# A change to a kernel

A Trainium2 kernel in raw Bass. Each change is traced through the code before it is run; then its result is given, and at the end why.

## The inputs

From the reference program:

~~~python
kernel_name = 'mk_seq_preln_d4_jaxref_r8_fb8ea1'
~~~

The reference program's inputs, by name, type and shape:

~~~text
L0_attn_x: float32 [4, 1024, 128]
L0_attn_W_Q: float32 [128, 128]
L0_attn_W_K: float32 [128, 128]
L0_attn_W_V: float32 [128, 128]
L0_attn_W_O: float32 [128, 128]
L0_ffn_w_gate: float32 [128, 8]
L0_ffn_w_expert: float32 [128, 128]
L0_ffn_b_expert: float32 [128]
L1_attn_qkv_w: float32 [3072, 128]
L1_attn_z_w: float32 [1024, 128]
L1_attn_b_w: float32 [8, 128]
L1_attn_a_w: float32 [8, 128]
L1_attn_conv_w: float32 [3072, 1, 4]
L1_attn_dt_bias: float32 [8]
L1_attn_A_log: float32 [8]
L1_attn_norm_w: float32 [128]
L1_attn_out_w: float32 [128, 1024]
L1_ffn_Wqkv: float32 [6, 128, 3072]
L1_ffn_q_scale: float32 [6, 64]
L1_ffn_k_scale: float32 [6, 64]
L1_ffn_Wo: float32 [6, 1024, 128]
L1_ffn_ln_g: float32 [6, 128]
L1_ffn_ln_b: float32 [6, 128]
L1_ffn_W1: float32 [6, 128, 682]
L1_ffn_b1: float32 [6, 682]
L1_ffn_W2: float32 [6, 341, 128]
L1_ffn_b2: float32 [6, 128]
L2_ffn_gate_w: float32 [8, 128]
L2_ffn_w1: float32 [8, 256, 128]
L2_ffn_w2: float32 [8, 128, 256]
L2_ffn_w3: float32 [8, 256, 128]
L3_attn_Wq: float32 [128, 128]
L3_attn_Wk: float32 [128, 128]
L3_attn_Wv: float32 [128, 128]
L3_attn_Wb: float32 [128, 4]
L3_attn_conv_q_w: float32 [128, 4]
L3_attn_conv_k_w: float32 [128, 4]
L3_attn_conv_v_w: float32 [128, 4]
L3_attn_local_w: float32 [128, 7]
L3_attn_mid_w: float32 [128, 25]
L3_attn_r_w1: float32 [184, 368]
L3_attn_r_b1: float32 [368]
L3_attn_r_w2: float32 [368, 16]
L3_attn_r_b2: float32 [16]
L3_attn_mix_w: float32 [4, 32]
L3_attn_onorm_w: float32 [32]
L3_attn_Wo: float32 [128, 128]
L3_ffn_router_w: float32 [8, 128]
L3_ffn_router_b: float32 [8]
L3_ffn_expert_w: float32 [8, 128, 128]
L3_ffn_expert_b: float32 [8, 128]
~~~

## The kernel

This version passes the check below. Parts that the changes do not touch are left out, as marked.

~~~python
from contextlib import ExitStack
import numpy as np
import concourse.bass as bass
from concourse import mybir
F32 = mybir.dt.float32
U32 = mybir.dt.uint32
ACT = mybir.ActivationFunctionType
ALU = mybir.AluOpType
AX = mybir.AxisListType
ds = bass.ds
P = 128
BATCH = 4
BLOCKS = 8
TILES = BATCH * BLOCKS
SEQ = BLOCKS * P
# ... lines 16 to 26 left out
    def sb(self, name, shape, dt=F32):
        return self.ctx.enter_context(self.nc.sbuf_tensor(f"{self.name}_{name}", shape, dt))
# ... lines 29 to 41 left out
class Constants:
    def __init__(self, table):
        self.all = table
        (self.ident, self.ones, self.upto, self.after, self.strict, self.neg_upper,
# ... lines 46 to 58 left out
def spread(ap, n):
    return ap.unsqueeze(2).broadcast_to([ap.shape[0], ap.shape[1], n])
# ... lines 61 to 71 left out
def layernorm_stage(nc, X, XN, XNT, c):
    NGROUPS = TILES // LN_GROUP
    with Stage(nc, f"ln{nc.next_id()}") as st:
# ... lines 75 to 79 left out
        with nc.Block(no_gpsimd_drain=True) as block:
            @block.vector
            def _(v):
                def measure(g):
# ... lines 84 to 91 left out
                    r = slice(g * LN_GROUP, (g + 1) * LN_GROUP)
                    v.tensor_scalar(var[:, r], mv[:, r, 1], LN_EPS, None, ALU.add).then_inc(s["var_ready"], 1)
                def normalize(g):
                    r = slice(g * LN_GROUP, (g + 1) * LN_GROUP)
# ... lines 96 to 110 left out
            def _(a):
                for g in range(NGROUPS):
                    r = slice(g * LN_GROUP, (g + 1) * LN_GROUP)
# ... lines 114 to 149 left out
            @block.vector
            def _(v):
                for n, (dst, src) in enumerate(pairs):
                    a, b = src.shape
                    v.wait_ge(s["turned_ready"], n + 1)
                    v.tensor_copy(dst, turned[0:b, n % 4, 0:a]).then_inc(s["copied"], 1)
                v.wait_ge(s["copied"], len(pairs))
        st.end_step()
HEADS0 = 16
HD0 = P // HEADS0
HG = 4
ROWS = P // HG
NGRP = HEADS0 // HG
# ... lines 163 to 173 stand in the diff
        self.slot_a, self.slot_v, self.ring_a, self.ring_v = [], [], [], []
        for n in range(4):
            self.add_slot(("qkv", 0, n), "av")
        self.add_slot(("q", 0), "a")
        self.add_slot(("k", 0), "a")
# ... lines 179 to 207 stand in the diff
        self.slot[key] = len(self.slot_a)
        self.slot_a.append((self.slot_a[-1] if self.slot_a else 0) + ("a" in readers))
        self.slot_v.append((self.slot_v[-1] if self.slot_v else 0) + ("v" in readers))
    def add_ring(self, key, reader):
        self.ring[key] = len(self.ring_a)
        self.ring_a.append((self.ring_a[-1] if self.ring_a else 0) + (reader == "a"))
        self.ring_v.append((self.ring_v[-1] if self.ring_v else 0) + (reader == "v"))
    def ring_read_a(self, key):
        return self.ring_a[self.ring[key]]
    def ring_read_v(self, key):
        return self.ring_v[self.ring[key]]
    def slot_read_a(self, key):
        return self.slot_a[self.slot[key]]
    def slot_read_v(self, key):
        return self.slot_v[self.slot[key]]
WEIGH_HEADS = ((2, 3), (0, 1))
def l0_attention_stage(nc, X, XN, XNT, c, W_Q, W_K, W_V, W_O, alibi):
    with Stage(nc, "a0") as outer:
# ... lines 226 to 228 left out
        Qtok = outer.sb("Qtok", [P, 2, BLOCKS, HEADS0, ROWS])
        Ktok = XN.rearrange("p t (h r) -> p (t h) r", r=ROWS).rearrange("p (t h) r -> p t h r", h=HEADS0)
        Vaug = outer.sb("Vaug", [P, 2, BLOCKS, HEADS0, ROWS])
        slopes = outer.sb("slopes", [P, BLOCKS, HEADS0])
        pv = outer.ps("pv")
        with Stage(nc, "a0c") as st:
            s = st.sems("loaded q_zeroed zeroed")
            with nc.Block(no_gpsimd_drain=True) as block:
# ... lines 237 to 240 left out
                def _(g):
                    g.memset(Qtok[:], 0.0).then_inc(s["q_zeroed"], 1)
                    g.wait_ge(s["q_zeroed"], 1)
                    g.memset(Qtok[:, :, :, :, SLOPE_ROW:SLOPE_ROW + 1], 1.0).then_inc(s["q_zeroed"], 1)
                    g.memset(Qtok[:, :, :, :, MAX_ROW:MAX_ROW + 1], HEADROOM).then_inc(s["q_zeroed"], 1)
                    g.wait_ge(s["q_zeroed"], 3)
                @block.vector
                def _(v):
                    v.memset(Ktok, 0.0)
                    v.memset(Vaug[:], 0.0)
                    v.memset(pv[:], 0.0)
                    v.tensor_scalar(WT[:, 0, :], WT[:, 0, :], HD0 ** -0.5, None, ALU.mult).then_inc(s["zeroed"], 1)
                    v.wait_ge(s["zeroed"], 1)
                    v.memset(Ktok[:, :, :, MAX_ROW:MAX_ROW + 1], 1.0)
                    v.memset(Vaug[:, :, :, :, HD0:HD0 + 1], 1.0)
                    v.wait_ge(s["loaded"], 16)
                    v.tensor_copy(Ktok[:, :, :, SLOPE_ROW], slopes[:]).then_inc(s["zeroed"], 1)
                    v.wait_ge(s["zeroed"], 2)
            st.end_step()
        with Stage(nc, "a0h") as st:
            causal_heads(nc, st, X, XNT, c, WT, WOT, Qtok, Ktok, Vaug, pv)
def causal_heads(nc, st, X, XNT, c, WT, WOT, Qtok, Ktok, Vaug, pv):
    plan = HeadPlan()
    QT = st.sb("QT", [P, 2, SEQ])
# ... lines 265 to 271 stand in the diff
    OT = st.sb("OT", [P, 2, 512])
    slots = st.ps("slots", (P, 4, 512))
    ring = st.ps("ring", (P, 3, 512))
    s = st.sems("slot_full slot_a slot_v ring_full ring_a ring_v weighed sums_out max_done masked "
                "diagonal rsum_done max_reset")
    def slot_of(key):
        n = plan.slot[key] % 2
        return slots[:, 2 * n:2 * n + 2, :]
    def ring_of(key):
        return ring[:, plan.ring[key] % 3, :]
    def heads_of(g, j0, n):
        return slice(g * HG + j0, g * HG + j0 + n)
    with nc.Block(no_gpsimd_drain=True) as block:
        @block.tensor
        def _(pe):
            def take_slot(key):
                i = plan.slot[key]
                if i >= 2:
                    if plan.slot_a[i - 2]:
                        pe.wait_ge(s["slot_a"], plan.slot_a[i - 2])
                    if plan.slot_v[i - 2]:
                        pe.wait_ge(s["slot_v"], plan.slot_v[i - 2])
                return slot_of(key)
            def take_ring(key):
                i = plan.ring[key]
                if i >= 3:
                    if plan.ring_a[i - 3]:
                        pe.wait_ge(s["ring_a"], plan.ring_a[i - 3])
                    if plan.ring_v[i - 3]:
                        pe.wait_ge(s["ring_v"], plan.ring_v[i - 3])
                return ring_of(key)
            def project(b, n):
                o = take_slot(("qkv", b, n))
                for k in range(2):
                    at = (b * BLOCKS + 2 * n + k) * P
                    last = pe.matmul(o[:, k, 0:3 * P], XNT[:, at:at + P], WT[:].rearrange("p w n -> p (w n)"),
                                     start=True, stop=True)
                last.then_inc(s["slot_full"], 1)
            def turn(n, tok, key):
                o = take_slot(key)
                for t in range(BLOCKS):
# ... lines 313 to 360 stand in the diff
                    last = pe.transpose(o[:, t * P:(t + 1) * P],
                                        Qtok[:, n // NGRP % 2, 4 * k + t, heads_of(n % NGRP, 0, HG), :]
                                        .rearrange("p h r -> p (h r)"), c.ident)
                last.then_inc(s["ring_full"], 1)
            def turn_sums(n, k):
                o = take_ring(("o", n, k))
                pe.wait_ge(s["sums_out"], 2 * n + k + 1)
                for t in range(4):
                    last = pe.transpose(o[:, t * P:(t + 1) * P], sums[:, k, t * P:(t + 1) * P], c.ident)
                last.then_inc(s["ring_full"], 1)
            def turn_mixed(b, k):
                o = take_ring(("ot", b, k))
                pe.wait_ge(s["ring_v"], plan.ring_read_v(("o", b * NGRP + NGRP - 1, k)))
                for t in range(4):
                    last = pe.transpose(o[:, t * P:(t + 1) * P], O[:, b % 2, 4 * k + t, :], c.ident)
                last.then_inc(s["ring_full"], 1)
            def output(b, k):
                o = take_ring(("out", b, k))
                pe.wait_ge(s["ring_a"], plan.ring_read_a(("ot", b, k)))
                for t in range(4):
                    last = pe.matmul(o[:, t * P:(t + 1) * P], OT[:, k, t * P:(t + 1) * P], WOT[:], start=True, stop=True)
# ... lines 382 to 420 stand in the diff
        def _(a):
            def split(b, n):
                key = ("qkv", b, n)
                a.wait_ge(s["slot_full"], plan.slot[key] + 1)
                for w, tok in enumerate((Qtok[:, b % 2], Ktok, Vaug[:, b % 2])):
                    last = a.activation(tok[:, 2 * n, :, 0:HD0],
                                        slot_of(key)[:, 0, w * P:(w + 1) * P].rearrange("p (h d) -> p h d", d=HD0),
                                        ACT.Copy)
                last.then_inc(s["slot_a"], 1)
            def keep(key, to):
                a.wait_ge(s["slot_full"], plan.slot[key] + 1)
                a.activation(to, slot_of(key).rearrange("p k n -> p (k n)"), ACT.Copy).then_inc(s["slot_a"], 1)
            def keep_set(n):
# ... lines 434 to 441 stand in the diff
                    for j in WEIGH_HEADS[half]:
                        key = ("weigh", n, r, j)
                        a.wait_ge(s["ring_full"], plan.ring[key] + 1)
                        a.activation(E[:, m % 3, j, 0:w], ring_of(key)[:, 0:w], ACT.Exp).then_inc(s["ring_a"], 1)
            def take_sums(n, k):
                a.wait_ge(s["weighed"], n * ROUNDS0 + CHUNK_END[k] + 1)
                a.activation(sums[:, k, :], pv[:], ACT.Copy).then_inc(s["sums_out"], 1)
            def keep_ring(key, to):
                a.wait_ge(s["ring_full"], plan.ring[key] + 1)
                a.activation(to, ring_of(key), ACT.Copy).then_inc(s["ring_a"], 1)
            for n in range(4):
                split(0, n)
# ... lines 454 to 493 stand in the diff
                v.wait_ge(s["slot_full"], plan.slot[key] + 1)
                for w, tok in enumerate((Qtok[:, b % 2], Ktok, Vaug[:, b % 2])):
# ... lines 496 to 526 stand in the diff
                o = ring_of(key).rearrange("p (t h d) -> p t h d", t=4, h=HG)
                count["rsum"] += 1
                v.reciprocal(rsum[:], o[:, :, :, HD0]).then_inc(s["rsum_done"], 1)
                v.wait_ge(s["rsum_done"], count["rsum"])
                g = n % NGRP
                v.tensor_tensor(O[:, n // NGRP % 2, 4 * k:4 * k + 4, g * HG * HD0:(g + 1) * HG * HD0]
                                .rearrange("p t (h d) -> p t h d", d=HD0), o[:, :, :, 0:HD0],
                                rsum[:].unsqueeze(3).broadcast_to([P, 4, HG, HD0]), ALU.mult).then_inc(s["ring_v"], 1)
            def add_output(b, k):
                key = ("out", b, k)
                v.wait_ge(s["ring_full"], plan.ring[key] + 1)
                mine = X[:, b * BLOCKS + 4 * k:b * BLOCKS + 4 * k + 4, :]
                v.tensor_tensor(mine, ring_of(key).rearrange("p (t d) -> p t d", t=4), mine,
                                ALU.add).then_inc(s["ring_v"], 1)
            for n in range(4):
# ... lines 542 to 556 stand in the diff
    st.end_step()
EXPERTS = 8
CAPACITY = 100
def l0_ffn_stage(nc, X, XNT, c, w_gate, w_expert, b_expert):
    with Stage(nc, "f0") as outer:
        wg = outer.sb("wg", [P, EXPERTS])
        we = outer.sb("we", [P, P])
        bias = outer.sb("bias", [1, P])
        seen = outer.sb("seen", [P, EXPERTS])
        with Stage(nc, "f0w") as st:
            s = st.sems("loaded")
            with nc.Block(no_gpsimd_drain=True) as block:
                @block.sync
# ... lines 570 to 578 left out
        with Stage(nc, "f0s") as st:
# ... lines 580 to 582 left out
            at = st.sb("at", [P, G, 8], U32)
# ... lines 584 to 588 left out
            add = st.sb("add", [P, EXPERTS])
# ... lines 590 to 593 left out
            with nc.Fori(0, TILES // G) as i:
                with nc.Block(no_gpsimd_drain=True) as block:
# ... lines 596 to 618 left out
                    def _(v):
# ... lines 620 to 625 left out
                        v.tensor_tensor(ex[:], lg[:], top[:, :, 0:1].broadcast_to([P, G, EXPERTS]),
                                        ALU.subtract).then_inc(s["shifted"], 1)
                        for j in range(G):
                            last = v.max_index(at[:, j, :], top[:, j, :], lg[:, j, :])
                        step(last)
                        step(v.tensor_copy(atf[:], at[:]))
# ... lines 632 to 635 left out
                        step(v.tensor_reduce(total[:], ex[:], AX.X, ALU.add))
# ... lines 637 to 640 left out
                        v.tensor_reduce(keep[:], kept[:], AX.X, ALU.add)
                        step(v.tensor_reduce(add[:], choice[:].rearrange("p j e -> p e j"), AX.X, ALU.add))
# ... lines 643 to 656 left out
def l1_gates_stage(nc, XNT, c, a_b_wT, dt_row, alog_row, g_all, beta_all):
    H = HEADS1
    with Stage(nc, "g1") as outer:
# ... lines 660 to 677 left out
        with Stage(nc, "g1s") as st:
# ... lines 679 to 683 left out
            with nc.Fori(0, TILES // G) as i:
                with nc.Block(no_gpsimd_drain=True) as block:
# ... lines 686 to 705 left out
                    def _(v):
# ... lines 707 to 715 left out
                        v.tensor_tensor(g_all[:, ds(i * G, G), :], relu[:], rate[:].broadcast_to([P, G, H]),
# ... lines 717 to 719 left out
def l1_attention_stage(nc, X, XNT, c, d):
    H = HEADS1
    xnt4 = XNT[:].rearrange("p (b s) -> p b s", b=BATCH)
    with Stage(nc, "a1") as outer:
# ... lines 724 to 727 left out
        rows = outer.sb("rows", [1, 2 * H + P])
        norm_w = outer.sb("norm_w", [P, 1, P])
        masks = outer.sb("masks", [P, len(LEVELS), P])
        with Stage(nc, "a1c") as st:
            pn = st.ps("pn", (P, P))
            s = st.sems("loaded row_ready done")
            with nc.Block(no_gpsimd_drain=True) as block:
                @block.sync
                def _(sp):
                    sp.dma_start(rows[:, 0:H], d["L1_attn_dt_bias"].rearrange("(a d) -> a d", a=1)).then_inc(s["loaded"], 16)
                    sp.dma_start(rows[:, H:2 * H], d["L1_attn_A_log"].rearrange("(a d) -> a d", a=1)).then_inc(s["loaded"], 16)
                    sp.dma_start(rows[:, 2 * H:], d["L1_attn_norm_w"].rearrange("(a d) -> a d", a=1)).then_inc(s["loaded"], 16)
# ... lines 740 to 742 left out
                def _(pe):
                    pe.wait_ge(s["loaded"], 64)
                    pe.matmul(pn[:], c.ones[0:1, :], rows[:, 2 * H:], start=True, stop=True).then_inc(s["row_ready"], 1)
# ... lines 746 to 751 left out
        l1_gates_stage(nc, XNT, c, abT, rows[:, 0:H], rows[:, H:2 * H], g_all, beta_all)
# ... lines 753 to 791 left out
def delta_chunk_steps(nc, st, X, xnt4, c, wT, taps, S, hist, gh, bh, masks, norm_w):
# ... lines 793 to 796 left out
    ga, E, Eincl, Estrict = (st.sb(n, four) for n in ("ga", "E", "Eincl", "Estrict"))
# ... lines 798 to 809 left out
    def pipeline_step(block, k, chained, prepare=None, recur=None):
# ... lines 811 to 908 left out
        def _(a):
# ... lines 910 to 917 left out
            if prepare is not None:
# ... lines 919 to 921 left out
                for at, n in enumerate((1, 0, 2)):
# ... lines 923 to 930 left out
                a.activation(E[:], bank[4][:], ACT.Exp).then_inc(s["E_ready"], 1)
# ... lines 932 to 950 left out
        def _(g):
# ... lines 952 to 956 left out
            if prepare is not None:
# ... lines 958 to 963 left out
                g.tensor_tensor(Estrict[:], E[:], c.strict.unsqueeze(1).broadcast_to(four), ALU.mult).then_inc(s["strict_ready"], 1)
                g.wait_ge(s["N_ready"], k + 1)
                for n in range(K):
                    g.tensor_tensor(Nlev[:, n], N[:], masks[:, n:n + 1, :].broadcast_to(four), ALU.mult).then_inc(s["Nlev_ready"], 1)
                    if n == 2:
                        g.tensor_tensor(Eincl[:], E[:], c.upto.unsqueeze(1).broadcast_to(four), ALU.mult).then_inc(s["incl_ready"], 1)
# ... lines 970 to 973 left out
        def _(v):
            step = Chain(v, s["chain"])
            step.n = chained[0]
            def convolve(at, n):
                v.wait_ge(s["raw_copied"], 3 * k + at + 1)
# ... lines 979 to 985 left out
            if prepare is not None:
# ... lines 987 to 994 left out
                v.tensor_tensor(ga[:], c.after.unsqueeze(1).broadcast_to(four), spread(gcol[:], P), ALU.mult).then_inc(s["ga_ready"], 1)
# ... lines 996 to 1019 left out
            if recur is not None:
# ... lines 1021 to 1023 left out
                step(v.tensor_reduce(msq[:], osq[:], AX.X, ALU.add))
# ... lines 1025 to 1044 left out
            if prepare is not None:
                idn = c.ident.unsqueeze(1).broadcast_to(four)
# ... lines 1047 to 1051 left out
                for n in range(1, K):
# ... lines 1053 to 1061 left out
                    if n == 2:
# ... lines 1063 to 1066 left out
                        v.tensor_tensor(gatez[:, w], gatez[:, w], norm_w[:].broadcast_to(four),
# ... lines 1068 to 1099 left out
HDW = 64
INNER = HEADSW * HDW
WINDOW = 32
KEYS = WINDOW + P
HALFW = P // 2
# ... lines 1105 to 1110 left out
def l1_ffn_stage(nc, X, padded, XNT, c, d):
    Y = padded[:, 1:TILES + 1, :]
    with Stage(nc, "w") as outer:
# ... lines 1114 to 1136 left out
        with nc.Fori(0, DEPTH) as l:
            with Stage(nc, "wl") as st:
# ... lines 1139 to 1141 left out
                with nc.Block(no_gpsimd_drain=True) as block:
                    @block.sync
                    def _(sp):
# ... lines 1145 to 1152 left out
                        for n, (k0, k1) in enumerate(PIECES):
                            loads.append((w2[0:k1 - k0, n, :], d["L1_ffn_W2"][ds(l, 1), k0:k1, :].rearrange("a p n -> (a p) n")))
                            for half in range(2):
                                loads.append((b1[0:k1 - k0, half, n:n + 1],
                                              d["L1_ffn_b1"][ds(l, 1), half * UNITS + k0:half * UNITS + k1]
# ... lines 1158 to 1167 left out
                    def _(v):
# ... lines 1169 to 1171 left out
                        for n in range(2):
                            v.tensor_tensor(scaled[:, 2 * n], rope[:, 2 * n],
                                            qks[:, n:n + 1, :].broadcast_to([P, BLOCKS + 1, HDW]), ALU.mult)
                            for k in range(2):
                                o, p = k * 32, 32 - k * 32
                                v.tensor_tensor(scaled[:, 2 * n + 1, :, o:o + 32], rope[:, 2 * n + 1, :, o:o + 32],
                                                qks[:, n:n + 1, p:p + 32].broadcast_to([P, BLOCKS + 1, 32]), ALU.mult)
# ... lines 1179 to 1191 left out
def window_attention_steps(nc, st, Y, XNT, c, scaled, band, has_prev, shifts, wqkv, wo):
    H = HEADSW
# ... lines 1194 to 1199 left out
    rot, part = (XNT[:, n * 2 * INNER:(n + 1) * 2 * INNER].rearrange("p (n h d) -> p n h d", n=2, d=HDW)
# ... lines 1201 to 1225 left out
    def pipeline_step(block, k, u, project=None, score=None, attend=None):
        w = 1 - u
        @block.gpsimd
        def _(g):
# ... lines 1230 to 1235 left out
            if score is not None:
# ... lines 1237 to 1239 left out
                g.tensor_tensor(kT[:, w, :, 0:WINDOW], kT[:, u, :, P:KEYS],
                                has_prev[:, 1, ds(project[1], 1)].unsqueeze(2).broadcast_to([P, H // 2, WINDOW]),
                                ALU.mult).then_inc(s["kT_kept"], 1)
            if project is not None:
                for n, done in enumerate(("q_rot", "k_sum")):
                    g.wait_ge(s["part_ready"], 2 * k + n + 1)
                    g.tensor_tensor(rot[:, n], rot[:, n], part[:, n], ALU.add).then_inc(s[done], 1)
            if score is not None:
# ... lines 1248 to 1265 left out
        def _(a):
# ... lines 1267 to 1300 left out
            if score is not None:
# ... lines 1302 to 1305 left out
            if score is not None:
# ... lines 1307 to 1318 left out
            if score is not None:
# ... lines 1320 to 1328 left out
        def _(pe):
            def scores(n):
                hs = groups[n]
                m = len(hs) // 2
                if k >= 1 or n >= 1:
                    pe.wait_ge(s["sc_ready"], NG * k + n)
                for h in hs:
                    bank, at = (h - hs[0]) // m, (h - hs[0]) % m * KEYS
                    last = pe.matmul(scored[:, bank, at:at + KEYS], qT[:, u, h, :], kT[:, u, h // 2, :],
# ... lines 1338 to 1344 left out
            def turn(n, first, done):
                for i in range(H // 2):
                    last = pe.transpose(front[:, first + i // 4, (i % 4) * P:(i % 4 + 1) * P],
                                        rot[:, n, 2 * i:2 * i + 2, :].rearrange("p h d -> p (h d)"), c.ident)
                last.then_inc(s[done], 1)
# ... lines 1350 to 1363 left out
            if score is not None:
# ... lines 1365 to 1382 left out
            if score is not None:
# ... lines 1384 to 1410 left out
            if score is not None:
                scores(2)
            if project is not None:
# ... lines 1414 to 1416 left out
                turn(0, 2, "qT_ps")
# ... lines 1418 to 1423 left out
            if project is not None:
                pe.wait_ge(s["k_rot"], k + 1)
                pe.wait_ge(s["v_ready"], k + 1)
                turn(1, 0, "kT_ps")
# ... lines 1428 to 1433 left out
        def _(v):
            def masked_max(n):
                hs = groups[n]
                m = len(hs) // 2
# ... lines 1438 to 1440 left out
                at = hs[0]
                v.tensor_tensor(sc[:, at:at + 2 * m, :].rearrange("p (k a) x -> p k a x", k=2),
                                scored[:, :, 0:m * KEYS].rearrange("p k (a x) -> p k a x", a=m),
                                band[:, ds(score[1], 1), :].unsqueeze(2).broadcast_to([P, 2, m, KEYS]),
                                ALU.add).then_inc(s["sc_ready"], 1)
                v.wait_ge(s["sc_ready"], NG * k + n + 1)
                v.tensor_reduce(smax[:, at:at + 2 * m], sc[:, at:at + 2 * m, :], AX.X, ALU.max).then_inc(s["max_ready"], 1)
                v.wait_ge(s["max_ready"], NG * k + n + 1)
                v.scalar_tensor_tensor(out=bias[:, at:at + 2 * m], in0=smax[:, at:at + 2 * m], scalar=-1.0,
                                       in1=rnorm[:, u, 0, at:at + 2 * m], op0=ALU.mult, op1=ALU.mult).then_inc(s["bias_ready"], 1)
            def rotate(n, ready):
                src = front[:, 2 * n:2 * n + 2, :].rearrange("p k (h d) -> p (k h) d", d=HDW)
                cos = scaled[:, 2 * n, ds(project[1], 1), :].broadcast_to([P, H, HDW])
# ... lines 1454 to 1459 left out
                for i in range(2):
                    p0, p1 = i * 32, 32 - i * 32
                    last = v.tensor_tensor(part[:, n, :, p0:p0 + 32], src[:, :, p1:p1 + 32],
                                           sin[:, :, p0:p0 + 32].broadcast_to([P, H, 32]), ALU.mult)
# ... lines 1464 to 1467 left out
            if score is not None:
# ... lines 1469 to 1477 left out
            if project is not None:
                if k >= 1:
                    v.wait_ge(s["rnorm_ready"], 3 * k)
                v.tensor_reduce(norm[:].rearrange("p n h -> p (n h)"), sq[:].rearrange("p n h d -> p (n h) d"),
                                AX.X, ALU.add).then_inc(s["norm_in"], 1)
            if score is not None:
# ... lines 1484 to 1499 left out
            if score is not None:
# ... lines 1501 to 1528 left out
    with nc.Fori(0, BATCH) as b:
        with nc.Fori(0, BLOCKS // STEPS) as i:
            with nc.Block(no_gpsimd_drain=True) as block:
                for k in range(STEPS):
                    place = i * STEPS + k
                    at = b * BLOCKS + place
                    pipeline_step(block, k, k % 2, project=(at + 1, place + 1), score=(at, place), attend=at - 1)
# ... lines 1536 to 1539 left out
def geglu_steps(nc, st, Y, c, shifts, w1, w2, b1, gb):
# ... lines 1541 to 1552 left out
    with nc.Block(no_gpsimd_drain=True) as block:
        def tiles_of(i):
            return slice(i * G, (i + 1) * G)
# ... lines 1556 to 1585 left out
        def _(pe):
            def shift(i):
# ... lines 1588 to 1590 left out
                rows = xf[:, :, HALFW:P]
                pe.matmul(rows, shifts[:, 0, :], Y[:, tiles_of(i), HALFW:P], start=True, stop=False)
                if i % PER_BATCH == 0:
                    pe.matmul(rows[:, 1:G, :], shifts[:, 1, :], Y[:, t0:t0 + G - 1, HALFW:P], start=False, stop=True)
                else:
                    pe.matmul(rows, shifts[:, 1, :], Y[:, t0 - 1:t0 + G - 1, HALFW:P], start=False, stop=True)
                pe.matmul(xf[:, :, 0:HALFW], c.ident, Y[:, tiles_of(i), 0:HALFW], start=True,
                          stop=True).then_inc(s["shifted"], 1)
            def turn(i):
                pe.wait_ge(s["xn_ready"], i + 1)
                if i >= 1:
                    pe.wait_ge(s["xnT_ready"], i)
                for j in range(G):
                    last = pe.transpose(xnp[:, j * P:(j + 1) * P], xn[:, j, :], c.ident)
                last.then_inc(s["xn_ps"], 1)
# ... lines 1606 to 1627 left out
            turn(0)
            shift(1)
            pe.wait_ge(s["ones_set"], 1)
            for i in range(GROUPS):
# ... lines 1632 to 1639 left out
                if i + 1 < GROUPS:
                    turn(i + 1)
# ... lines 1642 to 1698 left out
def l2_attention_stage(nc, X, XN, XNT, c):
    with Stage(nc, "a2") as st:
# ... lines 1701 to 1704 left out
        diag = st.sb("diag", [P, BLOCKS, P])
# ... lines 1706 to 1708 left out
        E = st.sb("E", [P, BLOCKS, SEQ])
# ... lines 1710 to 1714 left out
        with nc.Fori(0, BATCH) as b:
            with nc.Block(no_gpsimd_drain=True) as block:
                @block.scalar
                def _(a):
# ... lines 1719 to 1723 left out
                    for t in range(BLOCKS):
                        a.wait_ge(s["sim_ready"], t + 1)
                        a.activation(E[:, t, :], sim[:, t % 2, :], ACT.Exp).then_inc(s["exps"], 1)
# ... lines 1727 to 1731 left out
                def _(v):
# ... lines 1733 to 1735 left out
                    v.tensor_reduce(norm2[:], squares[:], AX.X, ALU.add).then_inc(s["norm2_ready"], 1)
# ... lines 1737 to 1739 left out
                    for t in range(BLOCKS):
                        last = v.tensor_scalar(diag[:, t, :], c.ident, rnorm[:, t:t + 1], None, ALU.mult)
# ... lines 1742 to 1762 left out
                def _(pe):
                    pe.wait_ge(s["diag_ready"], 1)
                    for t in range(BLOCKS):
                        last = pe.matmul(wide[:, 0, t * P:(t + 1) * P], c.ones, diag[:, t, :], start=True, stop=True)
# ... lines 1767 to 1778 left out
                    for t in range(BLOCKS):
                        if t >= 2:
                            pe.wait_ge(s["out_used"], t - 1)
                        for k in range(BLOCKS):
                            last = pe.matmul(out[:, t % 2, 0:P + 1], E[:, k, t * P:(t + 1) * P], xv[:, k, :],
# ... lines 1784 to 1788 left out
def l2_ffn_stage(nc, X, XNT, c, gate_w, w1, w2, w3):
    with Stage(nc, "f2") as outer:
# ... lines 1791 to 1801 left out
        with Stage(nc, "f2s") as st:
# ... lines 1803 to 1808 left out
            at = st.sb("at", [P, G, 8], U32)
# ... lines 1810 to 1821 left out
            with nc.Fori(0, TILES // G) as i:
                with nc.Block(no_gpsimd_drain=True) as block:
# ... lines 1824 to 1862 left out
                    def _(v):
# ... lines 1864 to 1869 left out
                        for j in range(G):
                            last = v.max_index(at[:, j, :], top[:, j, :], lg[:, j, :])
                        step(last)
                        v.tensor_scalar(size[:], lg[:], -1.0, None, ALU.mult)
                        step(v.tensor_copy(atf[:], at[:]))
# ... lines 1875 to 1879 left out
                        for ex, lim, k in ((ex1, lim1, 0), (ex2, lim2, 1)):
                            t = top[:, :, k:k + 1].broadcast_to([P, G, EXPERTS])
                            step(v.tensor_tensor(lim[:], size[:], t, ALU.max))
                            step(v.tensor_tensor(gap[:], t, lg[:], ALU.subtract))
                            step(v.scalar_tensor_tensor(out=lim[:], in0=lim[:], scalar=2 * JITTER, in1=gap[:],
                                                        op0=ALU.mult, op1=ALU.is_ge))
# ... lines 1886 to 1895 left out
                        v.tensor_reduce(total[:, 0, :], ex1[:], AX.X, ALU.add)
                        step(v.tensor_reduce(total[:, 1, :], ex2[:], AX.X, ALU.add))
# ... lines 1898 to 1947 left out
def l3_paths_stage(nc, outer, XNT, c, d, outs):
# ... lines 1949 to 1956 left out
    qk = outer.sb("qk", [P, 2, SEQ])
# ... lines 1958 to 1979 left out
    with nc.Fori(0, BATCH) as b:
        with Stage(nc, "a3p") as st:
            rawp = st.ps("rawp", (P, 3, SEQ))
            s = st.sems("raw_ready raw_copied conv_ready th_ready silu_ready done chain")
            with nc.Block(no_gpsimd_drain=True) as block:
# ... lines 1985 to 2002 left out
                def _(v):
# ... lines 2004 to 2016 left out
                    for n, dst in enumerate((qk[:, 0, :], qk[:, 1, :], vh[:, MID - 1:])):
# ... lines 2018 to 2025 left out
        with Stage(nc, "a3d") as st:
            l3_chunk_steps(nc, st, XNT, c, b, wb, masks, qk, vh, lm, S, outs)
def l3_chunk_steps(nc, st, XNT, c, b, wb, masks, qk, vh, lm, S, outs):
# ... lines 2029 to 2031 left out
    xs, q, k0, kn, kn_tok, q2, k2, R, u = (st.sb(n, [P, P]) for n in
                                           ("xs", "q", "k0", "kn", "kn_tok", "q2", "k2", "R", "u"))
# ... lines 2034 to 2044 left out
    def head(h):
        return slice(h * HD3, (h + 1) * HD3)
    with nc.Fori(0, BLOCKS) as ch:
        with nc.Block(no_gpsimd_drain=True) as block:
            @block.gpsimd
            def _(g):
                g.tensor_copy(k0[:], qk[:, 1, ds(ch * P, P)])
                g.tensor_copy(q[:], qk[:, 0, ds(ch * P, P)]).then_inc(s["q_ready"], 1)
# ... lines 2053 to 2056 left out
                for k in range(K):
                    g.tensor_tensor(Nlev[:, k], N[:], masks[:, k:k + 1, :].broadcast_to(four), ALU.mult).then_inc(s["Nlev_ready"], 1)
            @block.scalar
            def _(a):
                a.wait_ge(s["q_ready"], 1)
                a.activation(k2[:], k0[:], ACT.Square)
                a.activation(q2[:], q[:], ACT.Square).then_inc(s["sq_ready"], 1)
# ... lines 2064 to 2075 left out
            def _(pe):
                def heads_of(out, lhs, rhs, sem):
                    for h in range(HEADS3):
                        last = pe.matmul(out[:, h, :], lhs(h), rhs(h), start=True, stop=True)
                    last.then_inc(sem, 1)
# ... lines 2081 to 2086 left out
                pe.matmul(small[:, 0, 0:HEADS3], q2[:], c.head_blocks[:, 0:P:HD3], start=True, stop=True)
# ... lines 2088 to 2121 left out
            def _(v):
# ... lines 2123 to 2141 left out
                v.tensor_tensor(AT[:], big[:, :, 1], c.upto.unsqueeze(1).broadcast_to(four), ALU.mult).then_inc(s["AT_ready"], 1)
# ... lines 2143 to 2171 left out
def l3_router_stage(nc, outer, X, XNT, c, d, outs):
# ... lines 2173 to 2180 left out
    rows = outer.sb("rows", [1, 2, P])
# ... lines 2182 to 2366 left out
def l3_ffn_stage(nc, X, XNT, c, router_w, router_b, expert_w, expert_b):
    with Stage(nc, "f3") as outer:
# ... lines 2369 to 2382 left out
        with Stage(nc, "f3s") as st:
# ... lines 2384 to 2386 left out
            at = st.sb("at", [P, G, 8], U32)
# ... lines 2388 to 2449 left out
def build(nc, d, out, stages):
    with ExitStack() as ctx:
        def sb(name, shape):
            return ctx.enter_context(nc.sbuf_tensor(name, shape, F32))
        X = sb("X", [P, TILES, P])
# ... lines 2455 to 2457 left out
        for k, stage in enumerate(SUBLAYERS):
            if k in stages:
                with ExitStack() as inner:
                    padded = inner.enter_context(nc.sbuf_tensor(f"XN{k}", [P, TILES + 2, P], F32))
                    XN = padded[:, 1:TILES + 1, :]
                    XNT = inner.enter_context(nc.sbuf_tensor(f"XNT{k}", [P, TILES * P], F32))
# ... lines 2464 to 2491 left out
def more_constants():
    j, i = np.arange(P)[:, None], np.arange(P)[None, :]
    masks = [(j // (2 * n) == i // (2 * n)) & (j // n % 2 == 0) & (i // n % 2 == 1) for n in LEVELS]
    half = np.arange(0, HDW, 2, dtype=np.float32)
# ... lines 2496 to 2508 left out
    key = (np.arange(BLOCKS)[:, None] * P - WINDOW + np.arange(KEYS)[None, :])[None]
# ... lines 2510 to 2549 left out
~~~

## The check

Each version is built for the chip and then run in the instruction-level simulator with its race detector on. The run must end, and the outputs must be finite and agree with the reference within bounds. A version can fail by a data race, a semaphore race, a deadlock, NaN or inf, wrong values, a read of memory that it has not written, or a refusal by the build. The simulator fills memory that was never written with NaN and refuses most reads of bytes that still belong to an earlier tile.

## Change 1, to the kernel above

~~~diff
--- before.py
+++ after.py
@@ -163,11 +163,17 @@
 SETS = BATCH * NGRP
 SLOPE_ROW, MAX_ROW = HD0, HD0 + 1
 HEADROOM = 16.0
-SCORE_ROUNDS = [(t, k, min(512, (t + 1) * P - k * 512)) for t in range(BLOCKS) for k in range(t // 4 + 1)]
-WEIGH_ROUNDS = [(k, kb, min(512, (k + 1) * 512 - kb * P)) for k in range(2) for kb in range(4 * (k + 1))]
-ROUNDS0 = len(SCORE_ROUNDS)
-DIAGONAL = [kb // 4 == k for k, kb, _ in WEIGH_ROUNDS]
-CHUNK_END = (3, ROUNDS0 - 1)
+SCORE_ROUNDS = [[(0, 0, 128, 0), (2, 0, 384, 128)], [(1, 0, 256, 0), (5, 1, 256, 256)], [(3, 0, 512, 0)],
+                [(4, 0, 512, 0)], [(5, 0, 512, 0)], [], [(4, 1, 128, 0), (6, 1, 384, 128)], [(6, 0, 512, 0)],
+                [(7, 0, 512, 0)], [(7, 1, 512, 0)]]
+WEIGH_ROUNDS = [[(0, 0, 512, 0)], [(0, 1, 384, 0), (0, 3, 128, 384)], [(0, 2, 256, 0)],
+                [(1, 0, 512, 0)], [(1, 1, 512, 0)], [(1, 2, 512, 0)], [(1, 3, 512, 0)],
+                [(1, 4, 512, 0)], [(1, 5, 384, 0), (1, 7, 128, 384)], [(1, 6, 256, 0)]]
+ROUNDS0 = len(WEIGH_ROUNDS)
+TURN_ROUND = 5
+LAST_EARLY = 2
+CHUNK_START, CHUNK_END = (0, 3), (2, 9)
+DIAGONAL = [any(kb // 4 == k for k, kb, _, _ in pieces) for pieces in WEIGH_ROUNDS]
 class HeadPlan:
     def __init__(self):
         self.slot, self.ring = {}, {}
@@ -179,29 +185,28 @@
         for s in range(SETS + 2):
             for r in range(ROUNDS0):
                 for half in range(2):
-                    if s < SETS:
+                    if s < SETS and r != TURN_ROUND:
                         self.add_slot(("score", s, r, half), "v")
+                    if s + 1 < SETS and r == TURN_ROUND:
+                        self.add_slot(("qk"[half], s + 1), "a")
                     if 1 <= s <= SETS:
                         for j in WEIGH_HEADS[half]:
                             self.add_ring(("weigh", s - 1, r, j), "a")
                 if s % NGRP == NGRP - 1 and s + 1 < SETS and 1 <= r <= 4:
                     self.add_slot(("qkv", s // NGRP + 1, r - 1), "av")
-                if s + 1 < SETS and r == 9:
-                    self.add_slot(("q", s + 1), "a")
-                    self.add_slot(("k", s + 1), "a")
                 if s < SETS and r == 7:
                     self.add_ring(("q2", s, 0), "a")
                 if 1 <= s <= SETS and r == 1:
                     self.add_ring(("q2", s - 1, 1), "a")
-                if 1 <= s <= SETS and r == 6:
+                if 1 <= s <= SETS and r == 5:
                     self.add_ring(("o", s - 1, 0), "v")
                 if s >= 2 and r == 2:
                     self.add_ring(("o", s - 2, 1), "v")
                 if s >= 2 and (s - 2) % NGRP == NGRP - 1:
-                    if r == 5:
+                    if r == 4:
                         self.add_ring(("ot", (s - 2) // NGRP, 0), "a")
                         self.add_ring(("ot", (s - 2) // NGRP, 1), "a")
-                    if r == 9:
+                    if r == 8:
                         self.add_ring(("out", (s - 2) // NGRP, 0), "v")
                         self.add_ring(("out", (s - 2) // NGRP, 1), "v")
     def add_slot(self, key, readers):
@@ -265,7 +270,7 @@
     KT = st.sb("KT", [P, 3, SEQ])
     QT2 = st.sb("QT2", [P, 2, 512])
     E = st.sb("E", [P, 3, HG, 512])
-    part = st.sb("part", [P, 2, 2, HG])
+    part = st.sb("part", [P, 2, 4, HG])
     O = st.sb("O", [P, 2, BLOCKS, P])
     sums = st.sb("sums", [P, 2, 512])
     rsum = st.sb("rsum", [P, 4, HG])
@@ -313,48 +318,51 @@
                     last = pe.transpose(o[:, t // 4, t % 4 * P:(t % 4 + 1) * P],
                                         tok[:, t, heads_of(n % NGRP, 0, HG), :].rearrange("p h r -> p (h r)"), c.ident)
                 last.then_inc(s["slot_full"], 1)
-            def turn_set(n):
+            def turn_half(n, half):
                 b = n // NGRP
-                if n % NGRP == 0 and b >= 2:
-                    pe.wait_ge(s["max_reset"], b - 1)
-                if n % NGRP == 0:
+                if half == 0 and n % NGRP == 0:
+                    if b >= 2:
+                        pe.wait_ge(s["max_reset"], b - 1)
                     pe.wait_ge(s["slot_a"], plan.slot_read_a(("qkv", b, 3)))
                     pe.wait_ge(s["slot_v"], plan.slot_read_v(("qkv", b, 3)))
-                turn(n, Qtok[:, b % 2], ("q", n))
-                turn(n, Ktok, ("k", n))
+                if half == 0:
+                    turn(n, Qtok[:, b % 2], ("q", n))
+                else:
+                    turn(n, Ktok, ("k", n))
             def score(n, r, half):
-                t, k, w = SCORE_ROUNDS[r]
                 o = take_slot(("score", n, r, half))
-                for i in range(2):
-                    j = 2 * half + i
-                    rows = slice(j * ROWS, (j + 1) * ROWS)
-                    last = pe.matmul(o[:, i, 0:w], QT[rows, n % 2, t * P:(t + 1) * P],
-                                     KT[rows, n % 3, k * 512:k * 512 + w], start=True, stop=True)
+                for t, k, w, at in SCORE_ROUNDS[r]:
+                    for i in range(2):
+                        j = 2 * half + i
+                        rows = slice(j * ROWS, (j + 1) * ROWS)
+                        last = pe.matmul(o[:, i, at:at + w], QT[rows, n % 2, t * P:(t + 1) * P],
+                                         KT[rows, n % 3, k * 512:k * 512 + w], start=True, stop=True)
                 last.then_inc(s["slot_full"], 1)
             def again(n, r, half):
-                k, kb, w = WEIGH_ROUNDS[r]
                 for j in WEIGH_HEADS[half]:
                     o = take_ring(("weigh", n, r, j))
                     rows = slice(j * ROWS, (j + 1) * ROWS)
-                    pe.matmul(o[:, 0:w], KT[rows, n % 3, kb * P:(kb + 1) * P], QT2[rows, k, 512 - w:512],
-                              start=True, stop=True).then_inc(s["ring_full"], 1)
+                    for k, kb, w, at in WEIGH_ROUNDS[r]:
+                        last = pe.matmul(o[:, at:at + w], KT[rows, n % 3, kb * P:(kb + 1) * P],
+                                         QT2[rows, k, 512 - w:512], start=True, stop=True)
+                    last.then_inc(s["ring_full"], 1)
             def weigh(n, r):
-                k, kb, w = WEIGH_ROUNDS[r]
                 m = n * ROUNDS0 + r
                 pe.wait_ge(s["ring_a"], plan.ring_read_a(("weigh", n, r, WEIGH_HEADS[1][1])))
                 if DIAGONAL[r]:
                     pe.wait_ge(s["diagonal"], n * sum(DIAGONAL) + sum(DIAGONAL[:r + 1]))
-                if kb == 0 and 2 * n + k > 0:
-                    pe.wait_ge(s["sums_out"], 2 * n + k)
-                for j in range(HG):
-                    last = pe.matmul(pv[j * ROWS:(j + 1) * ROWS, 512 - w:512],
-                                     Vaug[:, n // NGRP % 2, kb, n % NGRP * HG + j, :], E[:, m % 3, j, 0:w],
-                                     start=(kb == 0), stop=(r in CHUNK_END))
+                if r in CHUNK_START and m > 0:
+                    pe.wait_ge(s["sums_out"], 2 * n + CHUNK_START.index(r))
+                for k, kb, w, at in WEIGH_ROUNDS[r]:
+                    for j in range(HG):
+                        last = pe.matmul(pv[j * ROWS:(j + 1) * ROWS, 512 - w:512],
+                                         Vaug[:, n // NGRP % 2, kb, n % NGRP * HG + j, :], E[:, m % 3, j, at:at + w],
+                                         start=(r in CHUNK_START), stop=(r in CHUNK_END))
                 last.then_inc(s["weighed"], 1)
             def turn_shifted(n, k):
                 o = take_ring(("q2", n, k))
                 if k == 0:
-                    pe.wait_ge(s["slot_v"], plan.slot_read_v(("score", n, 3, 1)))
+                    pe.wait_ge(s["slot_v"], plan.slot_read_v(("score", n, LAST_EARLY, 1)))
                 else:
                     pe.wait_ge(s["max_done"], n + 1)
                 for t in range(4):
@@ -382,39 +390,40 @@
                 last.then_inc(s["ring_full"], 1)
             for n in range(4):
                 project(0, n)
-            turn_set(0)
+            turn_half(0, 0)
+            turn_half(0, 1)
             for n in range(SETS + 2):
                 if n < SETS:
                     pe.wait_ge(s["slot_a"], plan.slot_read_a(("k", n)))
                 for r in range(ROUNDS0):
-                    if 1 <= n <= SETS and r in (0, 4):
-                        pe.wait_ge(s["ring_a"], plan.ring_read_a(("q2", n - 1, r // 4)))
+                    if 1 <= n <= SETS and r in CHUNK_START:
+                        pe.wait_ge(s["ring_a"], plan.ring_read_a(("q2", n - 1, CHUNK_START.index(r))))
                     for half in range(2):
-                        if n < SETS:
+                        if n < SETS and r != TURN_ROUND:
                             score(n, r, half)
+                        if n + 1 < SETS and r == TURN_ROUND:
+                            turn_half(n + 1, half)
                         if 1 <= n <= SETS:
                             again(n - 1, r, half)
-                    if r == 0 and n >= 2:
-                        weigh(n - 2, ROUNDS0 - 1)
-                    if r >= 1 and 1 <= n <= SETS:
-                        weigh(n - 1, r - 1)
+                        if half == 0 and r == 0 and n >= 2:
+                            weigh(n - 2, ROUNDS0 - 1)
+                        if half == 0 and r >= 1 and 1 <= n <= SETS:
+                            weigh(n - 1, r - 1)
                     if n % NGRP == NGRP - 1 and n + 1 < SETS and 1 <= r <= 4:
                         project(n // NGRP + 1, r - 1)
-                    if n + 1 < SETS and r == 9:
-                        turn_set(n + 1)
                     if n < SETS and r == 7:
                         turn_shifted(n, 0)
                     if 1 <= n <= SETS and r == 1:
                         turn_shifted(n - 1, 1)
-                    if 1 <= n <= SETS and r == 6:
+                    if 1 <= n <= SETS and r == 5:
                         turn_sums(n - 1, 0)
                     if n >= 2 and r == 2:
                         turn_sums(n - 2, 1)
                     if n >= 2 and (n - 2) % NGRP == NGRP - 1:
-                        if r == 5:
+                        if r == 4:
                             turn_mixed((n - 2) // NGRP, 0)
                             turn_mixed((n - 2) // NGRP, 1)
-                        if r == 9:
+                        if r == 8:
                             output((n - 2) // NGRP, 0)
                             output((n - 2) // NGRP, 1)
         @block.scalar
@@ -434,8 +443,8 @@
                 keep(("q", n), QT[:, n % 2, :])
                 keep(("k", n), KT[:, n % 3, :])
             def exps(n, r):
-                k, kb, w = WEIGH_ROUNDS[r]
                 m = n * ROUNDS0 + r
+                w = sum(piece[2] for piece in WEIGH_ROUNDS[r])
                 if m >= 3:
                     a.wait_ge(s["weighed"], m - 2)
                 for half in range(2):
@@ -454,40 +463,42 @@
             keep_set(0)
             for n in range(SETS + 2):
                 for r in range(ROUNDS0):
+                    if n >= 2 and r == 0:
+                        take_sums(n - 2, 1)
+                    if 1 <= n <= SETS and r == CHUNK_START[1]:
+                        take_sums(n - 1, 0)
+                    if n + 1 < SETS and r == TURN_ROUND:
+                        keep_set(n + 1)
                     if 1 <= n <= SETS:
                         exps(n - 1, r)
-                    if n >= 2 and r == 0:
-                        take_sums(n - 2, 1)
-                    if 1 <= n <= SETS and r == CHUNK_END[0] + 1:
-                        take_sums(n - 1, 0)
                     if n % NGRP == NGRP - 1 and n + 1 < SETS and 1 <= r <= 4:
                         split(n // NGRP + 1, r - 1)
-                    if n + 1 < SETS and r == 9:
-                        keep_set(n + 1)
                     if n < SETS and r == 7:
                         keep_ring(("q2", n, 0), QT2[:, 0, :])
                     if 1 <= n <= SETS and r == 1:
                         keep_ring(("q2", n - 1, 1), QT2[:, 1, :])
-                    if n >= 2 and (n - 2) % NGRP == NGRP - 1 and r == 5:
+                    if n >= 2 and (n - 2) % NGRP == NGRP - 1 and r == 4:
                         keep_ring(("ot", (n - 2) // NGRP, 0), OT[:, 0, :])
                         keep_ring(("ot", (n - 2) // NGRP, 1), OT[:, 1, :])
         @block.gpsimd
         def _(g):
             for n in range(SETS):
                 for r in range(ROUNDS0):
+                    m = n * ROUNDS0 + r
                     if DIAGONAL[r]:
-                        m = n * ROUNDS0 + r
+                        at = [piece[3] for piece in WEIGH_ROUNDS[r]]
                         g.wait_ge(s["ring_a"], plan.ring_read_a(("weigh", n, r, WEIGH_HEADS[1][1])))
-                        if r == 8 and n % NGRP == NGRP - 1:
-                            b = n // NGRP
-                            g.wait_ge(s["ring_a"], plan.ring_read_a(("q2", n, 1)))
-                            g.memset(Qtok[:, b % 2, :, :, MAX_ROW:MAX_ROW + 1], HEADROOM).then_inc(s["max_reset"], 1)
-                        g.affine_select(E[:, m % 3, :, 0:P], E[:, m % 3, :, 0:P], pattern=[[0, HG], [1, P]],
-                                        compare_op=ALU.is_ge, fill=0.0, base=0,
-                                        channel_multiplier=-1).then_inc(s["diagonal"], 1)
+                        for x in at:
+                            last = g.affine_select(E[:, m % 3, :, x:x + P], E[:, m % 3, :, x:x + P],
+                                                   pattern=[[0, HG], [1, P]], compare_op=ALU.is_ge, fill=0.0, base=0,
+                                                   channel_multiplier=-1)
+                        last.then_inc(s["diagonal"], 1)
+                    if r == ROUNDS0 - 1 and n % NGRP == NGRP - 1 and n // NGRP + 2 < BATCH:
+                        b = n // NGRP
+                        g.wait_ge(s["ring_a"], plan.ring_read_a(("q2", n, 1)))
+                        g.memset(Qtok[:, b % 2, :, :, MAX_ROW:MAX_ROW + 1], HEADROOM).then_inc(s["max_reset"], 1)
         @block.vector
         def _(v):
-            mask = c.neg_upper.unsqueeze(1).broadcast_to([P, 2, P])
             count = {"masked": 0, "rsum": 0}
             def split(b, n):
                 key = ("qkv", b, n)
@@ -496,31 +507,28 @@
                     last = v.tensor_copy(tok[:, 2 * n + 1, :, 0:HD0],
                                          slot_of(key)[:, 1, w * P:(w + 1) * P].rearrange("p (h d) -> p h d", d=HD0))
                 last.then_inc(s["slot_v"], 1)
-            def row_max(n, r):
-                t, k, w = SCORE_ROUNDS[r]
-                if k == t // 4:
-                    for half in range(2):
-                        key = ("score", n, r, half)
-                        v.wait_ge(s["slot_full"], plan.slot[key] + 1)
-                        diag = slot_of(key)[:, :, w - P:w]
-                        v.tensor_tensor(diag, diag, mask, ALU.add).then_inc(s["masked"], 1)
-                        count["masked"] += 1
-                for half in range(2):
-                    key = ("score", n, r, half)
-                    hs = heads_of(n % NGRP, 2 * half, 2)
-                    to = Qtok[:, n // NGRP % 2, t, hs, MAX_ROW] if t < 4 else part[:, t % 2, k, 2 * half:2 * half + 2]
-                    if k == t // 4:
-                        v.wait_ge(s["masked"], count["masked"] - 1 + half)
-                    else:
-                        v.wait_ge(s["slot_full"], plan.slot[key] + 1)
-                    last = v.tensor_reduce(to, slot_of(key)[:, :, 0:w], AX.X, ALU.max, negate=True)
-                    last.then_inc(s["slot_v"], 1)
-                if k == 1:
-                    v.wait_ge(s["slot_v"], plan.slot_read_v(key))
-                    last = v.tensor_tensor(Qtok[:, n // NGRP % 2, t, heads_of(n % NGRP, 0, HG), MAX_ROW],
-                                           part[:, t % 2, 0, :], part[:, t % 2, 1, :], ALU.min)
-                    if t == BLOCKS - 1:
-                        last.then_inc(s["max_done"], 1)
+            def row_max(n, r, half):
+                key = ("score", n, r, half)
+                v.wait_ge(s["slot_full"], plan.slot[key] + 1)
+                o = slot_of(key)
+                pieces = SCORE_ROUNDS[r]
+                diag = [at + w - P for t, k, w, at in pieces if k == t // 4]
+                if diag:
+                    for x in diag:
+                        last = v.tensor_tensor(o[:, :, x:x + P], o[:, :, x:x + P],
+                                               c.neg_upper.unsqueeze(1).broadcast_to([P, 2, P]), ALU.add)
+                    last.then_inc(s["masked"], 1)
+                    count["masked"] += 1
+                    v.wait_ge(s["masked"], count["masked"])
+                hs = heads_of(n % NGRP, 2 * half, 2)
+                for t, k, w, at in pieces:
+                    to = Qtok[:, n // NGRP % 2, t, hs, MAX_ROW] if t < 4 else part[:, k, t - 4, 2 * half:2 * half + 2]
+                    last = v.tensor_reduce(to, o[:, :, at:at + w], AX.X, ALU.max, negate=True)
+                last.then_inc(s["slot_v"], 1)
+            def join_max(n):
+                v.wait_ge(s["slot_v"], plan.slot_read_v(("score", n, ROUNDS0 - 1, 1)))
+                v.tensor_tensor(Qtok[:, n // NGRP % 2, 4:8, heads_of(n % NGRP, 0, HG), MAX_ROW], part[:, 0], part[:, 1],
+                                ALU.min).then_inc(s["max_done"], 1)
             def normalize(n, k):
                 key = ("o", n, k)
                 v.wait_ge(s["ring_full"], plan.ring[key] + 1)
@@ -542,15 +550,18 @@
                 split(0, n)
             for n in range(SETS + 2):
                 for r in range(ROUNDS0):
-                    if n < SETS:
-                        row_max(n, r)
+                    if n < SETS and r != TURN_ROUND:
+                        row_max(n, r, 0)
+                        row_max(n, r, 1)
+                    if n < SETS and r == ROUNDS0 - 1:
+                        join_max(n)
                     if n % NGRP == NGRP - 1 and n + 1 < SETS and 1 <= r <= 4:
                         split(n // NGRP + 1, r - 1)
-                    if 1 <= n <= SETS and r == 6:
+                    if 1 <= n <= SETS and r == 5:
                         normalize(n - 1, 0)
                     if n >= 2 and r == 2:
                         normalize(n - 2, 1)
-                    if n >= 2 and (n - 2) % NGRP == NGRP - 1 and r == 9:
+                    if n >= 2 and (n - 2) % NGRP == NGRP - 1 and r == 8:
                         add_output((n - 2) // NGRP, 0)
                         add_output((n - 2) // NGRP, 1)
             v.wait_ge(s["ring_v"], plan.ring_read_v(("out", BATCH - 1, 1)))
~~~

### Trace

1. The diff in order.
- Tables: ROUNDS0 goes from 12 to 10, rounds become lists of pieces, and TURN_ROUND=5, LAST_EARLY=2, CHUNK_START and CHUNK_END are set.
- HeadPlan: no score at r=5; the q/k slots move there; "o" moves to r=5, "ot" to r=4, "out" to r=8.
- `part` becomes [P,2,4,HG].
- PE: `turn_half`, piecewise `score`/`again`/`weigh`; `weigh` now sits between the halves.
- Scalar: `take_sums` and `keep_set` precede `exps`.
- GpSimd: one select per diagonal piece; the max_reset memset moves to r=9, batches 0 and 1 only.
- Vector: `row_max` per half, a new `join_max`, `mask` removed.

2. Do the tables cover everything? Scores: r0 has t=0 (w128) and t=2 (w384); r1 has t=1 (256) and t=5,k=1 (256); r2 t=3; r3 4/0; r4 5/0; r6 4/1 and 6/1; r7 6/0; r8 7/0; r9 7/1. All 12 old pairs appear once. Each packed width ends at 512, one 2 KiB bank. Weights: k=0 has kb 0,1,3,2 with w 512,384,128,256; k=1 has kb 0..4, 5+7, 6. The widths equal (k+1)*512-kb*128. Complete.

3. Plan order against PE order. At r=5 the plan adds q, two ring weighs, k, two ring weighs; PE runs `turn_half(n+1, half)` then `again`. At the other rounds score comes first, then again, project, q2, o, ot, out, the same on both sides. Scalar's ring increments at a round are four exps, then q2 or ot, as the plan counts them. Vector's slot increments are row_max 0, row_max 1, split, again as counted. The cumulative thresholds hold.

4. Can PE and Scalar lock at r=5? Scalar's `keep_set(n+1)` waits for the k slot before `exps(n-1,5)`. PE needs meanwhile: the q slot, two ring takes, weigh(n-1,4), the k slot. With ot present the ring runs W4a..d, OT0, OT1, W5a, W5b; W5a needs W4d and W5b needs OT0, both read by Scalar in r=4. The weigh needs exps(n-1,4), done. The k slot's predecessor by two is qkv 3 or score(4,1), read in r=4. No cycle.

5. Can the early `take_sums` lock? At loop n, r=3, Scalar waits `weighed` >= (n-1)*10+3, which is weigh(n-1,2). PE issues that after score(n,3,0) and again(n-1,3,0); those two ring takes need round-2 entries, or o(n-2,1), which Vector reads in r=2. At r=0, weigh(n-2,9) needs only exps(n-2,9) and its diagonal from loop n-1. In loop 17 `again` is absent and `weigh(15,9)` still issues at half 0. No cycle.

6. `pv` reuse. weigh(n,0) waits sums_out 2n (skipped at m=0) and weigh(n,3) waits 2n+1. Scalar increments it on completing its read of pv. So ACT reading and PE writing that bank are ordered. Starts are at r=0 and 3 only, each one full 512-wide piece; the Trainium skill's PSUM page says start clears a bank by written quadrant, and the four heads occupy four quadrants. The later pieces accumulate on columns already set.

7. Two `start=True` matmuls into one score or ring bank: does the second destroy the first? The same page says only bits are cleared, not data, and nothing accumulates there. Different row tiles of one tiling mode, writing one bank × quadrant with no wait between them as here, would collide; score's i picks the bank, so bank i takes only row tile 2*half+i, and each `again` ring bank takes one j. Closed.

8. Diagonal. r0,1,2,7,8,9 give sum 6; pieces in r1 and r8 start at 0 and 384, and every piece there is diagonal. The selects touch disjoint 128-column ranges after ring_a shows all four exps done. One increment follows both; each Q7 core keeps its own instruction order, and the instruction completes only when all cores have written. weigh waits n*6 plus the prefix, e.g. n=0,r=8: 5. exps rewrites E m%3 only after `weighed` m-2, that is weigh(m-3). Ordered.

9. `row_max` offsets: r0 masks x=0 and 384; r1 x=128 and 384; r2 384; r3, r4, r7, r8 none; r6 0 and 384; r9 384. Each is the last block of its diagonal piece. The masked wait reads the just-incremented count, so the reduction reads finished masks. The mask operand is SBUF, so only one PSUM input is used. Round 1's write goes to `part[:,1,1]`; t=4..7 with k=0 and 1 are all written by r=9. `join_max` waits slot_v for score(n,9,1), then reads part[:,0] and part[:,1], both [P,4,4], into Qtok 4:8 of shape [P,4,4]. Every byte has a writer first.

10. Are shifted queries turned too early? k=0 needs t=0..3, finished in r0, r1, r2; PE at r=7 waits slot_v for score(n,2,1). k=1 waits max_done n+1. QT2[:,0] is rewritten at r=7 after exps(n-1,7), hence after again of rounds 0..2. PE waits q2(n-1,1) at r=3 by `CHUNK_START.index(3)` = 1, before k=1 rounds.

11. Turning set n+1 at r=5 rather than 9: QT parity n+1 belonged to n-1, whose scores ended in loop n-1; KT slot (n+1)%3 belonged to n-2, last read by again(n-2,9) in loop n-1. q's slot_full follows those on PE, which completes in order. For loop 3, qkv 3 is split in r=4 and half 0 waits for it on both semaphores; K follows on the same queue. Vector's writes to MAX_ROW go to set n's heads, not n+1's.

12. max_reset: set 8 is turned in loop 7 and waits 1, produced by n=3,r=9, after exps(3,9) in loop 4 and q2(3,1). Set 12 in loop 11 waits 2, from n=7, in loop 8. The memset follows the last read of that MAX_ROW through the q2 wait, and batch 2's row_max follows PE's wait. Batches 2 and 3 need no reset, having no successor.

13. Tail and mixed output. o(last,1) is normalized at r=2, ot turned at r=4 behind its ring_v wait, out at r=8 behind ring_a. sums[:,k] is rewritten after a `weighed` value that follows turn_sums on PE. `part` grows by 64 bytes. `mask` and `turn_set` have no remaining printed use.

14. The riskiest new access is Scalar's `keep_set(n+1)` ahead of exps(n-1,5), a possible cycle; it closes because PE's intervening takes depend only on r=4 reads. No fault was found, so the forecast is a pass.

Verdict before the run: it passes the check (chance of passing: 90 in 100).

### Result

The version passed the check. It also gave the right result on a Trainium2 chip.

## Why change 1 passed

A near version failed with a semaphore race:

~~~text
SemaphoreRace: Pool (I-9121) clears semaphore 127:a0h_max_reset from 4 to 0 but is not ordered after these increments of it, which may then land after it:
  Pool (I-7771) (incremented it to 4)
~~~

From that version to this one:

~~~diff
--- before.py
+++ after.py
@@ -494,5 +494,5 @@
                                                    channel_multiplier=-1)
                         last.then_inc(s["diagonal"], 1)
-                    if r == ROUNDS0 - 1 and n % NGRP == NGRP - 1:
+                    if r == ROUNDS0 - 1 and n % NGRP == NGRP - 1 and n // NGRP + 2 < BATCH:
                         b = n // NGRP
                         g.wait_ge(s["ring_a"], plan.ring_read_a(("q2", n, 1)))
~~~

The rule comes from the message: a clear of a semaphore must be ordered after every earlier increment of it.

The easiest place to break this was the moved Pool reset. PE uses it only in `pe.wait_ge(s["max_reset"], b - 1)` under `if b >= 2`, so it waits for 1 and 2, never 3 or 4. The condition `n // NGRP + 2 < BATCH` leaves only batches 0 and 1 resetting, so the semaphore ends at 2 and PE's wait for 2 covers its last increment.

The near version lacked that term and reset for all four batches. Its fourth memset, at n = 15, r = 9, stood after Pool's last `affine_select`. No later Pool increment and no wait followed it, which matches "incremented it to 4" and the unordered clear by I-9121. The third is not named, likely because selects of set 12 and later, whose `diagonal` PE awaits, follow it in Pool's queue.

The kernel before the change also reset four times, but at `r == 8`, before that round's `affine_select(...).then_inc(s["diagonal"], 1)`. PE's wait on `diagonal` likely carried the order there.

The clear's own code is left out; only the message shows it.

The trace in hindsight. Step 12 decided it: it counted the increments PE awaits (1 and 2) and found that batches 2 and 3 need no reset. It justified this by data use alone and never tied it to the semaphore's clear, which the near version shows to be the real risk.

Step 2 is false in "The widths equal (k+1)*512-kb*128": for k=1 and kb 0 to 3 that gives 1024 to 640, while the table has 512, the former `min(512, ...)`.

Step 5 is false in "or o(n-2,1)": with that entry present, the first two takes of round 3 reuse the third and fourth entries of round 2; the third take reuses `o`. Its conclusion stands.

The pass settles the cycle doubts of steps 4, 5 and 14.

To carry over. When a change moves an incrementing instruction behind the last awaited instruction on its queue, check that its final increment still has a wait or a drain that orders it before the stage's clear of that semaphore, even if no data depends on it.
